# Raw Bass AdaLN block: batched novelty-gated attention, then a top-1 MoE that sorts tokens by expert through DRAM, with hand-placed semaphores on five engines

A Trainium2 kernel in raw Bass, reviewed for correctness before it was run.

## The reference

~~~python
import numpy as np
import jax
import jax.numpy as jnp
def _softmax(x, axis=-1):
    return jax.nn.softmax(x, axis=axis)
def _gelu(x):
    return jax.nn.gelu(x, approximate=True)
def _silu(x):
    return jax.nn.silu(x)
def _sigmoid(x):
    return jax.nn.sigmoid(x)
def _layernorm(x, axis=-1, eps=1e-05):
    m = jnp.mean(x, axis=axis, keepdims=True)
    v = jnp.var(x, axis=axis, keepdims=True)
    return (x - m) / jnp.sqrt(v + eps)
def _scatter_add(tgt, idx, src, axis=0):
    return tgt.at[idx].add(src)
def _segment_sum(src, seg, n):
    return jax.ops.segment_sum(src, seg, n)
kernel_name = 'mk_adaln_d1_jaxref_r8_53580a'
def setup_inputs(seed: int=0):
    np.random.seed(seed)
    _w = jnp.asarray
    def _L0_attn_setup():
        import math
        import jax, jax.numpy as jnp
        import numpy as np
        B, T, D = (8, 256, 128)
        def _gelu(x):
            c = math.sqrt(2.0 / math.pi)
            return 0.5 * x * (1.0 + jnp.tanh(c * (x + 0.044715 * x * x * x)))
        def _normalize(x, axis):
            n = jnp.linalg.norm(x, axis=axis, keepdims=True)
            return x / jnp.maximum(n, 1e-12)
        key = jax.random.key(seed)
        k1, k2 = jax.random.split(key)
        x = jax.random.normal(k1, (B, T, D), dtype=jnp.float32)
        ema_out = _normalize(jax.random.normal(k2, (D,), dtype=jnp.float32), 0)[..., 0] if False else None
        ema = jax.random.normal(k2, (D,), dtype=jnp.float32)
        ema = ema / jnp.maximum(jnp.linalg.norm(ema), 1e-12)
        return {'x': x, 'ema_out': ema, 'logit_decay': jnp.float32(math.log(0.9 / 0.1)), 'log_tau': jnp.float32(math.log(2.0)), 'log_blend': jnp.float32(math.log(0.3 / 0.7)), 'logit_blend_seq': jnp.float32(0.0)}
    _L0_attn_in = _L0_attn_setup()
    def _L0_ffn_setup():
        import jax, jax.numpy as jnp
        import numpy as np
        D_MODEL = 128
        D_FF = 512
        N_EXPERTS = 8
        INIT_SCALE = 0.1
        def _trunc_normal(key, shape, std):
            return std * jax.random.truncated_normal(key, -2.0, 2.0, shape, dtype=jnp.float32)
        key = jax.random.key(seed)
        ks = jax.random.split(key, 5)
        x = jax.random.normal(ks[0], (4, 128, D_MODEL), dtype=jnp.float32)
        router_W = _trunc_normal(ks[1], (D_MODEL, N_EXPERTS), INIT_SCALE / np.sqrt(D_MODEL))
        router_b = jnp.zeros((N_EXPERTS,), dtype=jnp.float32)
        W1 = _trunc_normal(ks[2], (N_EXPERTS, D_MODEL, D_FF), INIT_SCALE / np.sqrt(D_MODEL))
        b1 = jnp.zeros((N_EXPERTS, D_FF), dtype=jnp.float32)
        W2 = _trunc_normal(ks[3], (N_EXPERTS, D_FF, D_MODEL), INIT_SCALE / np.sqrt(D_FF))
        b2 = jnp.zeros((N_EXPERTS, D_MODEL), dtype=jnp.float32)
        return {'x': x, 'router_W': router_W, 'router_b': router_b, 'W1': W1, 'b1': b1, 'W2': W2, 'b2': b2}
    _L0_ffn_in = _L0_ffn_setup()
    _L0_c = _w((lambda *s: np.random.randn(*s).astype(np.float32) * 0.05)(4, 128))
    _L0_wmod = _w((lambda *s: np.random.randn(*s).astype(np.float32) * 0.05)(128, 6 * 128) * 128 ** (-0.5))
    _d = {'L0_attn_x': _L0_attn_in['x'], 'L0_attn_ema_out': _L0_attn_in['ema_out'], 'L0_attn_logit_decay': _L0_attn_in['logit_decay'], 'L0_attn_log_tau': _L0_attn_in['log_tau'], 'L0_attn_log_blend': _L0_attn_in['log_blend'], 'L0_attn_logit_blend_seq': _L0_attn_in['logit_blend_seq'], 'L0_ffn_router_W': _L0_ffn_in['router_W'], 'L0_ffn_router_b': _L0_ffn_in['router_b'], 'L0_ffn_W1': _L0_ffn_in['W1'], 'L0_ffn_b1': _L0_ffn_in['b1'], 'L0_ffn_W2': _L0_ffn_in['W2'], 'L0_ffn_b2': _L0_ffn_in['b2'], 'L0_c': _L0_c, 'L0_wmod': _L0_wmod}
    _x0 = _d['L0_attn_x']
    _d['L0_attn_x'] = jax.random.normal(jax.random.fold_in(jax.random.key(seed), 1), (4, 1024, 128), dtype=_x0.dtype)
    del _x0
    return _d
def reference(L0_attn_x, L0_attn_ema_out, L0_attn_logit_decay, L0_attn_log_tau, L0_attn_log_blend, L0_attn_logit_blend_seq, L0_ffn_router_W, L0_ffn_router_b, L0_ffn_W1, L0_ffn_b1, L0_ffn_W2, L0_ffn_b2, L0_c, L0_wmod):
    def _L0_attn_ref(x, ema_out, logit_decay, log_tau, log_blend, logit_blend_seq):
        import math
        import jax, jax.numpy as jnp
        import numpy as np
        B, T, D = (8, 256, 128)
        def _gelu(x):
            c = math.sqrt(2.0 / math.pi)
            return 0.5 * x * (1.0 + jnp.tanh(c * (x + 0.044715 * x * x * x)))
        def _normalize(x, axis):
            n = jnp.linalg.norm(x, axis=axis, keepdims=True)
            return x / jnp.maximum(n, 1e-12)
        Bx, Tx, Dx = x.shape
        tau = jnp.exp(log_tau)
        alpha = jax.nn.sigmoid(log_blend)
        w_seq = jax.nn.sigmoid(logit_blend_seq)
        out = _gelu(x)
        out_norm = _normalize(out, -1)
        ema_norm = ema_out / jnp.maximum(jnp.linalg.norm(ema_out), 1e-12)
        ema_sim = jnp.einsum('btd,d->bt', out_norm, ema_norm)
        sim_mat = jnp.einsum('btd,bsd->bts', out_norm, out_norm)
        causal = jnp.tril(jnp.ones((Tx, Tx), dtype=bool), k=-1)
        sim_past = jnp.where(causal[None], sim_mat, -2.0)
        seq_sim = jnp.max(sim_past, axis=-1)
        has_past = (jnp.arange(Tx) > 0)[None, :]
        seq_sim = jnp.where(has_past, seq_sim, ema_sim)
        familiarity = w_seq * seq_sim + (1.0 - w_seq) * ema_sim
        novelty = jnp.exp(-tau * familiarity)
        gate = 1.0 - alpha + alpha * novelty
        return out * gate[..., None]
    def _L0_ffn_ref(x, router_W, router_b, W1, b1, W2, b2):
        import jax, jax.numpy as jnp
        import numpy as np
        D_MODEL = 128
        D_FF = 512
        N_EXPERTS = 8
        INIT_SCALE = 0.1
        def _trunc_normal(key, shape, std):
            return std * jax.random.truncated_normal(key, -2.0, 2.0, shape, dtype=jnp.float32)
        logits = jnp.einsum('bsd,de->bse', x.astype(jnp.float32), router_W) + router_b
        probs = jax.nn.softmax(logits, axis=-1)
        top1 = jnp.argmax(probs, axis=-1)
        mask = jax.nn.one_hot(top1, N_EXPERTS, dtype=x.dtype)
        gates = mask * probs.astype(x.dtype)
        h = jax.nn.relu(jnp.einsum('bsd,edf->besf', x, W1) + b1[:, None, :])
        y = jnp.einsum('besf,efd->besd', h, W2) + b2[:, None, :]
        out = jnp.einsum('bse,besd->bsd', gates, y)
        return out
    x = L0_attn_x
    mod = (_silu(L0_c) @ L0_wmod).reshape(L0_c.shape[0], 6, 1, -1)
    sa, ca, ga, sb, cb, gb = (mod[:, 0], mod[:, 1], mod[:, 2], mod[:, 3], mod[:, 4], mod[:, 5])
    ga = (2 * (ga >= 0) - 1) * jnp.maximum(jnp.abs(ga), 0.25)
    gb = (2 * (gb >= 0) - 1) * jnp.maximum(jnp.abs(gb), 0.25)
    h = _layernorm(x, axis=-1) * (1 + ca) + sa
    x = x + ga * _L0_attn_ref(h, L0_attn_ema_out, L0_attn_logit_decay, L0_attn_log_tau, L0_attn_log_blend, L0_attn_logit_blend_seq)
    h = _layernorm(x, axis=-1) * (1 + cb) + sb
    x = x + gb * _L0_ffn_ref(h, L0_ffn_router_W, L0_ffn_router_b, L0_ffn_W1, L0_ffn_b1, L0_ffn_W2, L0_ffn_b2)
    return x
_drawn_inputs = setup_inputs
def setup_inputs(seed=0):
    import zlib
    import numpy as np
    out = dict(_drawn_inputs(seed))
    spreads = {'L0_ffn_router_b': (0.0, 0.8), 'L0_ffn_b1': (0.0, 0.8), 'L0_ffn_b2': (0.0, 0.8)}
    factors = {'L0_attn_ema_out': 8.0, 'L0_ffn_router_W': 8.0, 'L0_ffn_W1': 8.0, 'L0_ffn_W2': 8.0}
    for name, (base, spread) in spreads.items():
        noise = np.random.default_rng([zlib.crc32(name.encode()), seed]).standard_normal(out[name].shape)
        drawn = base * np.exp(spread * noise) if base else spread * noise
        out[name] = jnp.asarray(drawn.astype(out[name].dtype))
    for name, factor in factors.items():
        out[name] = (out[name] * factor).astype(out[name].dtype)
    return out
~~~

## The kernel

A first version; none has passed the check yet.

The kernel computes the whole layer in fp32. For each of four batches it runs modulated layernorm, tanh-GELU, causal maximum similarity and the gated residual, with the previous batch's router work interleaved. Each token row (h2, x1, scaled gate, token number) is scattered to a DRAM region for its expert. A table of at most 39 tiles then drives a four-stage expert pipeline over six slots, in which only the chosen expert's weights are used. Results return to token order through an indirect store that drops padding rows by its bounds check.

~~~python
import concourse.bass as bass
from concourse import mybir
from contextlib import ExitStack
f32, bf16, i32 = mybir.dt.float32, mybir.dt.bfloat16, mybir.dt.int32
ALU = mybir.AluOpType
ACT = mybir.ActivationFunctionType
AX = mybir.AxisListType
B, T, D = 4, 1024, 128
P = 128
NT = T // P
E, F = 8, 512
FC = F // P
TOKENS = B * T
TILES = (TOKENS + E * (P - 1)) // P
REGION = TOKENS + P
DUMMY = TILES - TOKENS // P
H2, X1, GG, TOK = 0, D, 2 * D, 3 * D
ROW = 3 * D + 4
LN_EPS = 1e-5
GELU_A = 0.044715
GELU_C = 0.7978845608028654
MASKED = -4.0
SLOTS = 6
SA, CA, GA, SB, CB, GB = range(6)
def wait_for(eng, sem, value):
    if not (isinstance(value, int) and value <= 0):
        eng.wait_ge(sem, value)
def build(nc, x_d, ema_d, decay_d, tau_d, blend_d, seq_d, rw_d, rb_d, w1_d, b1_d, w2_d, b2_d, c_d, wmod_d, out_d):
    ctx = ExitStack()
    with ctx:
        def sb(name, shape, dt=f32):
            return ctx.enter_context(nc.sbuf_tensor(name, shape, dt))
        def sem(name):
            return ctx.enter_context(nc.semaphore(name))
        rows_d = nc.dram_tensor("expert_rows", [E * REGION + DUMMY * P, ROW], f32, kind="Internal").ap()
        out_rows = out_d.rearrange("b t d -> (b t) d")
        ident = sb("ident", [P, P])
        ident_h = sb("ident_h", [P, P], bf16)
        mask_h = sb("mask_h", [P, P], bf16)
        before_h = sb("before_h", [P, P], bf16)
        ones_h = sb("ones_h", [P, P], bf16)
        ones = sb("ones", [P, P])
        minus_half = sb("minus_half", [P, NT])
        exp_less8 = sb("exp_less8", [P, NT, E])
        exp_base = sb("exp_base", [P, NT, E])
        row128 = sb("row128", [1, E, TOKENS // P])
        upto = sb("upto", [1, E, E])
        tile_no = sb("tile_no", [1, TILES, E])
        tok_no = sb("tok_no", [P, B * NT], i32)
        pad_row = sb("pad_row", [P, ROW])
        w1 = sb("w1", [P, E * F])
        w2 = sb("w2", [P, E * FC * D])
        b1 = sb("b1", [P, E * F])
        b2 = sb("b2", [P, E * D])
        rw = sb("rw", [P, E])
        rb = sb("rb", [P, E])
        wmod = sb("wmod", [P, 6 * D])
        mods = sb("mods", [P, B, 6, D])
        c4 = sb("c4", [B, D])
        sil = sb("sil", [P, 4, B])
        sil_b = sb("sil_b", [P, B, P])
        ema = sb("ema", [P, 4])
        scal = sb("scal", [P, 3])
        scal2 = sb("scal2", [P, 8])
        gsign = sb("gsign", [P, 2, D])
        gabs = sb("gabs", [P, 2, D])
        gmag = sb("gmag", [P, 2, D])
        xa = sb("xa", [P, NT, D])
        xr = sb("xr", [P, NT, D])
        st1 = sb("st1", [P, NT, 6])
        mv1 = sb("mv1", [P, NT, 2])
        var1 = sb("var1", [P, NT])
        rstd1 = sb("rstd1", [P, NT])
        nbias1 = sb("nbias1", [P, NT])
        xn1 = sb("xn1", [P, NT, D])
        hm1 = sb("hm1", [P, NT, D])
        h1 = sb("h1", [P, NT, D])
        sq = sb("sq", [P, NT, D])
        wg = sb("wg", [P, NT, D])
        th = sb("th", [P, NT, D])
        out2 = sb("out2", [P, NT, D])
        og = sb("og", [P, NT, D])
        junk = sb("junk", [P, NT, D])
        ss = sb("ss", [P, NT])
        ssc = sb("ssc", [P, NT])
        rn = sb("rn", [P, NT])
        on = sb("on", [P, NT, D])
        onT = sb("onT", [P, T])
        mx = sb("mx", [P, NT])
        fam1 = sb("fam1", [P, NT])
        fam = sb("fam", [P, NT])
        nov = sb("nov", [P, NT])
        gate = sb("gate", [P, NT])
        rows = sb("rows", [P, NT, ROW])
        st2 = sb("st2", [P, NT, 6])
        mv2 = sb("mv2", [P, NT, 2])
        var2 = sb("var2", [P, NT])
        rstd2 = sb("rstd2", [P, NT])
        nbias2 = sb("nbias2", [P, NT])
        xn2 = sb("xn2", [P, NT, D])
        hm2 = sb("hm2", [P, NT, D])
        h2T = sb("h2T", [P, T])
        lg = sb("lg", [P, NT, E])
        lmax = sb("lmax", [P, NT])
        lz = sb("lz", [P, NT, E])
        lexp = sb("lexp", [P, NT, E])
        lsum = sb("lsum", [P, NT])
        top = sb("top", [P, NT])
        cand = sb("cand", [P, NT, E])
        cmin = sb("cmin", [P, NT])
        hot = sb("hot", [P, NT, E], bf16)
        hot_new = sb("hot_new", [P, E])
        hot_sum = sb("hot_sum", [P, E], bf16)
        placed = sb("placed", [P, NT, E])
        placed2 = sb("placed2", [P, NT, E])
        posf = sb("posf", [P, NT])
        pos = sb("pos", [P, NT], i32)
        cnt = sb("cnt", [1, E])
        cmp1 = sb("cmp1", [1, E, TOKENS // P])
        ntile = sb("ntile", [1, E])
        cum = sb("cum", [1, E, E])
        tend = sb("tend", [1, E])
        past = sb("past", [1, TILES, E])
        past_n = sb("past_n", [1, TILES, E])
        ek = sb("ek", [1, TILES])
        skipped = sb("skipped", [1, TILES])
        rk = sb("rk", [1, TILES])
        rk2 = sb("rk2", [1, TILES])
        tile_exp = sb("tile_exp", [1, TILES], i32)
        tile_row = sb("tile_row", [1, TILES], i32)
        pad_at = sb("pad_at", [1, E], i32)
        tb = [sb(f"tb{s}", [P, ROW]) for s in range(SLOTS)]
        ob = [sb(f"ob{s}", [P, D]) for s in range(SLOTS)]
        h2s = [sb(f"h2s{s}", [P, P]) for s in range(2)]
        hid = [sb(f"hid{s}", [P, F]) for s in range(2)]
        hidT = [sb(f"hidT{s}", [P, F]) for s in range(2)]
        y1 = sb("y1", [P, D])
        y2 = sb("y2", [P, D])
        banks = ctx.enter_context(nc.psum_tensor("banks", [P, 8, 512], f32))
        p_turn = banks[:, 0:2, :].rearrange("p a n -> p (a n)")
        p_sim = [banks[:, 2:4, :].rearrange("p a n -> p (a n)"), banks[:, 4:6, :].rearrange("p a n -> p (a n)")]
        p_ema = banks[:, 6, 0:NT]
        p_logit = banks[:, 7, 0:NT * E].rearrange("p (t e) -> p t e", e=E)
        p_rank = banks[:, 7, NT * E:2 * NT * E].rearrange("p (t e) -> p t e", e=E)
        p_count = banks[:, 7, 0:E]
        p_h2T = [banks[:, a, 0:P] for a in (0, 1)]
        p_hid = [banks[:, a, :] for a in (2, 3)]
        p_hidT = [banks[:, a, :] for a in (4, 5)]
        p_y = [banks[:, a, 0:D] for a in (6, 7)]
        names = """ld_xa ld_xr ld_c ld_wmod ld_small ld_ema ld_w1 ld_w2 ld_b dummy_out pads_out rows_out
            pool_own consts ema_sq ema_ss ema_cl ema_rn ema_n c_T c_exp c_sil mod_ps mod_sb mods_ok scal_e scal_ok dve_prep
            bn1 mv1_d var1_d pw1 nb1 xn1_d hm1_d h1_d sq_d wg_d th_d out2_d og_d ss_d ssc_d pwn on_d
            tr1 onT_d ema_d2 sim_d mx_d fam1_d fam_d nov_d gate_d x1_d bn2 mv2_d var2_d pw2 nb2 xn2_d hm2_d h2_d
            tr2 h2T_d rt_d lg_d lmax_d lz_d lexp_d lsum_d top_d cand_d cmin_d hot_d rank_d hotn_d hots_d pl_d pl2_d posf_d pos_d
            gg_d tok_d cnt_d tab_own table_d
            t_h2T t_h2s t_hid t_hidb t_hidT t_hidr t_y t_y1 t_y2 t_fin""".split()
        S = {n: sem(n) for n in names}
        loaded = [sem(f"loaded{s}") for s in range(SLOTS)]
        stored = [sem(f"stored{s}") for s in range(SLOTS)]
        block = ctx.enter_context(nc.Block())
        def mod(b, which):
            return mods[:, b, which:which + 1, :].to_broadcast([P, NT, D]) if isinstance(b, int) else \
                mods[:, bass.ds(b, 1), which, :].to_broadcast([P, NT, D])
        def per_tile(col):
            return col.unsqueeze(2).to_broadcast([P, NT, D])
        def per_exp(col):
            return col.unsqueeze(2).to_broadcast([P, NT, E])
        def tile_at(i, j, d):
            q = 3 + j - d
            return 6 * i + q, q % SLOTS, i + q // SLOTS
        def steps(eng, step):
            for j in range(3, 6):
                step(-1, j)
            with eng.Fori(0, (TILES - 3) // SLOTS) as i:
                for j in range(SLOTS):
                    step(i, j)
            for j in range(3):
                step((TILES - 3) // SLOTS, j)
        def lives(i, j, d):
            n = tile_at(i, j, d)[0]
            return not isinstance(n, int) or 0 <= n < TILES
        def batches(eng, step):
            step(0)
            with eng.Fori(1, B - 1) as b:
                step(b)
            step(B - 1)
        def is_first(b):
            return isinstance(b, int) and b == 0
        def is_last(b):
            return isinstance(b, int) and b == B - 1
        @block.sync
        def _(sp):
            sp.dma_start(c4[:, :], c_d).then_inc(S["ld_c"], 16)
            sp.dma_start(xa[:, :, :], x_d[0].rearrange("(t p) d -> p t d", p=P)).then_inc(S["ld_xa"], 16)
            sp.dma_start(wmod[:, :], wmod_d).then_inc(S["ld_wmod"], 16)
            sp.dma_start(xr[:, :, :], x_d[0].rearrange("(t p) d -> p t d", p=P)).then_inc(S["ld_xr"], 16)
            sp.wait_ge(S["consts"], 1)
            sp.dma_start(rows_d[E * REGION:E * REGION + DUMMY * P, :].rearrange("(j p) c -> p j c", p=P),
                         pad_row[:, :].unsqueeze(1).to_broadcast([P, DUMMY, ROW])).then_inc(S["dummy_out"], 16)
            def step(b):
                src = x_d[b + 1] if isinstance(b, int) else x_d[bass.ds(b + 1, 1)].squeeze(0)
                src = src.rearrange("(t p) d -> p t d", p=P)
                sp.wait_ge(S["xn1_d"], 8 * b + 8)
                sp.dma_start(xa[:, :, :], src).then_inc(S["ld_xa"], 16)
                sp.wait_ge(S["x1_d"], 8 * b + 8)
                sp.dma_start(xr[:, :, :], src).then_inc(S["ld_xr"], 16)
            step(0)
            with sp.Fori(1, B - 1) as b:
                step(b)
            sp.wait_ge(S["table_d"], 1)
            for e in range(E):
                at = sp.value_load(pad_at[0:1, e:e + 1], min_val=0, max_val=E * REGION - P)
                sp.dma_start(rows_d[bass.ds(at, P), :], pad_row[:, :]).then_inc(S["pads_out"], 16)
            sp.wait_ge(S["rows_out"], 16 * B * NT)
            sp.wait_ge(S["pads_out"], 16 * E)
            sp.wait_ge(S["dummy_out"], 16)
            def load(n, slot, rnd):
                wait_for(sp, stored[slot], 16 * rnd if isinstance(rnd, int) and rnd <= 0 else rnd * 16)
                at = sp.value_load(tile_row[0:1, n:n + 1] if isinstance(n, int) else tile_row[0:1, bass.ds(n, 1)],
                                   min_val=0, max_val=E * REGION + (DUMMY - 1) * P)
                sp.dma_start(tb[slot][:, :], rows_d[bass.ds(at, P), :]).then_inc(loaded[slot], 16)
            steps(sp, lambda i, j: load(*tile_at(i, j, 0)) if lives(i, j, 0) else None)
            for slot in range(SLOTS):
                sp.wait_ge(stored[slot], 16 * ((TILES - 1 - slot) // SLOTS + 1))
        @block.gpsimd
        def _(pool):
            own = [0]
            def chain(ins):
                own[0] += 1
                ins.then_inc(S["pool_own"], 1)
                pool.wait_ge(S["pool_own"], own[0])
            chain(pool.memset(pad_row[:, :], 0.0))
            pool.memset(pad_row[:, TOK:TOK + 1].bitcast(i32), 1 << 20).then_inc(S["consts"], 1)
            pool.memset(minus_half[:, :], -0.5)
            chain(pool.memset(ones[:, :], 1.0))
            chain(pool.memset(ident[:, :], 0.0))
            pool.affine_select(out=ident[:, :], in_=ident[:, :], compare_op=ALU.not_equal, fill=1.0, base=0,
                               pattern=[[-1, P]], channel_multiplier=1).then_inc(S["consts"], 1)
            chain(pool.memset(ident_h[:, :], 0.0))
            chain(pool.memset(mask_h[:, :], 0.0))
            chain(pool.memset(before_h[:, :], 1.0))
            chain(pool.memset(ones_h[:, :], 1.0))
            pool.affine_select(out=ident_h[:, :], in_=ident_h[:, :], compare_op=ALU.not_equal, fill=1.0, base=0,
                               pattern=[[-1, P]], channel_multiplier=1).then_inc(S["consts"], 1)
            pool.affine_select(out=mask_h[:, :], in_=mask_h[:, :], compare_op=ALU.is_gt, fill=MASKED, base=0,
                               pattern=[[-1, P]], channel_multiplier=1).then_inc(S["consts"], 1)
            pool.affine_select(out=before_h[:, :], in_=before_h[:, :], compare_op=ALU.is_gt, fill=0.0, base=0,
                               pattern=[[1, P]], channel_multiplier=-1).then_inc(S["consts"], 1)
            chain(pool.memset(hot_sum[:, :], 0.0))
            def pow_half(out, in_, done):
                pool.tensor_tensor(out, in_, minus_half[:, 0:in_.shape[1]], ALU.pow).then_inc(done, 1)
            pool.wait_ge(S["var1_d"], 1)
            pow_half(rstd1[:, :], var1[:, :], S["pw1"])
            pool.wait_ge(S["ema_cl"], 1)
            pow_half(ema[:, 3:4], ema[:, 2:3], S["ema_rn"])
            big = dict(channel_multiplier=0, base=0, allow_small_or_imprecise_dtypes=True)
            pool.iota(exp_less8[:, :, :], [[0, NT], [1, E]], **{**big, "base": -E}).then_inc(S["consts"], 1)
            pool.iota(exp_base[:, :, :], [[0, NT], [REGION, E]], **big).then_inc(S["consts"], 1)
            pool.iota(row128[:, :, :], [[0, E], [P, TOKENS // P]], **big).then_inc(S["consts"], 1)
            pool.iota(tile_no[:, :, :], [[1, TILES], [0, E]], **big).then_inc(S["consts"], 1)
            pool.iota(tok_no[:, :], [[P, B * NT]], base=0, channel_multiplier=1).then_inc(S["consts"], 1)
            chain(pool.memset(upto[:, :, :], 1.0))
            pool.affine_select(out=upto[:, :, :], in_=upto[:, :, :], compare_op=ALU.is_ge, fill=0.0, base=0,
                               pattern=[[1, E], [-1, E]], channel_multiplier=0).then_inc(S["consts"], 1)
            def shift1(b):
                pool.wait_ge(S["hm1_d"], b + 1)
                if not is_first(b):
                    pool.wait_ge(S["out2_d"], b)
                pool.tensor_tensor(h1[:, :, :], hm1[:, :, :], mod(b, SA), ALU.add).then_inc(S["h1_d"], 1)
            def scatter(b):
                pool.wait_ge(S["tok_d"], b + 1)
                pool.wait_ge(S["gg_d"], NT * b + NT)
                pool.wait_ge(S["h2_d"], b + 1)
                pool.wait_ge(S["pos_d"], b + 1)
                for t in range(NT):
                    pool.indirect_dma_start(rows_d[:, :], bass.IndirectOffsetOnAxis(ap=pos[:, t:t + 1], axis=0),
                                            rows[:, t, :], None).then_inc(S["rows_out"], 16)
            shift1(0)
            def step(b):
                pool.wait_ge(S["ssc_d"], b + 1)
                if not is_first(b):
                    pool.wait_ge(S["on_d"], b)
                pow_half(rn[:, :], ssc[:, :], S["pwn"])
                if not is_first(b):
                    pool.wait_ge(S["x1_d"], 8 * b)
                pool.tensor_tensor(og[:, :, :], out2[:, :, :], mod(b, GA), ALU.mult).then_inc(S["og_d"], 1)
                if not is_last(b):
                    pool.wait_ge(S["var1_d"], b + 2)
                    pool.wait_ge(S["xn1_d"], 8 * b + 8)
                    pow_half(rstd1[:, :], var1[:, :], S["pw1"])
                if not is_first(b):
                    scatter(b - 1)
                if not is_last(b):
                    shift1(b + 1)
                pool.wait_ge(S["var2_d"], b + 1)
                pow_half(rstd2[:, :], var2[:, :], S["pw2"])
                pool.wait_ge(S["hm2_d"], b + 1)
                pool.tensor_tensor(rows[:, :, H2:H2 + D], hm2[:, :, :], mod(b, SB), ALU.add).then_inc(S["h2_d"], 1)
            batches(pool, step)
            scatter(B - 1)
            def put(i, j):
                if not lives(i, j, 3):
                    return
                n, slot, rnd = tile_at(i, j, 3)
                pool.wait_ge(S["t_fin"], n + 1)
                pool.indirect_dma_start(out_rows, bass.IndirectOffsetOnAxis(ap=tb[slot][:, TOK:TOK + 1].bitcast(i32), axis=0),
                                        ob[slot][:, :], None, bounds_check=TOKENS - 1, oob_is_err=False)\
                    .then_inc(stored[slot], 16)
            steps(pool, put)
        @block.scalar
        def _(act):
            act.dma_start(scal[:, 0:1], tau_d.unsqueeze(0).to_broadcast([P, 1])).then_inc(S["ld_small"], 16)
            act.dma_start(scal[:, 1:2], blend_d.unsqueeze(0).to_broadcast([P, 1])).then_inc(S["ld_small"], 16)
            act.dma_start(scal[:, 2:3], seq_d.unsqueeze(0).to_broadcast([P, 1])).then_inc(S["ld_small"], 16)
            act.dma_start(ema[:, 0:1], ema_d.unsqueeze(1)).then_inc(S["ld_ema"], 16)
            act.dma_start(rw[:, :], rw_d).then_inc(S["ld_small"], 16)
            act.dma_start(rb[:, :], rb_d.unsqueeze(0).to_broadcast([P, E])).then_inc(S["ld_small"], 16)
            act.wait_ge(S["c_T"], 1)
            act.activation(sil[:, 0, :], banks[:, 7, 0:B], ACT.Exp, scale=-1.0).then_inc(S["c_exp"], 1)
            act.wait_ge(S["ld_small"], 80)
            act.activation(scal2[:, 0:1], scal[:, 0:1], ACT.Exp).then_inc(S["scal_e"], 1)
            act.activation(scal2[:, 1:3], scal[:, 1:3], ACT.Exp, scale=-1.0).then_inc(S["scal_e"], 1)
            def normed(b, src, out, rstd, nbias, ready, done, used):
                act.wait_ge(ready, b + 1)
                if not is_first(b):
                    act.wait_ge(used, b)
                for t in range(NT):
                    act.activation(out[:, t, :], src(t), ACT.Identity, bias=nbias[:, t:t + 1],
                                   scale=rstd[:, t:t + 1]).then_inc(done, 1)
            def normed1(b):
                normed(b, lambda t: xa[:, t, :], xn1, rstd1, nbias1, S["nb1"], S["xn1_d"], S["hm1_d"])
            def mods_out(b):
                act.wait_ge(S["mod_ps"], b + 1)
                act.activation(mods[:, b, :, :].rearrange("p a d -> p (a d)"), p_sim[b % 2][:, 0:6 * D], ACT.Copy)\
                   .then_inc(S["mod_sb"], 1)
            mods_out(0)
            normed1(0)
            for b in range(1, B):
                mods_out(b)
            act.dma_start(w1[:, :].rearrange("p (e f) -> p e f", e=E), w1_d.rearrange("e d f -> d e f")).then_inc(S["ld_w1"], 16)
            act.dma_start(w2[:, :].rearrange("p (e c d) -> p e c d", e=E, c=FC),
                          w2_d.rearrange("e (c p) d -> p e c d", p=P)).then_inc(S["ld_w2"], 16)
            act.dma_start(b1[:, :], b1_d.rearrange("e f -> (e f)").unsqueeze(0).to_broadcast([P, E * F])).then_inc(S["ld_b"], 16)
            act.dma_start(b2[:, :], b2_d.rearrange("e d -> (e d)").unsqueeze(0).to_broadcast([P, E * D])).then_inc(S["ld_b"], 16)
            def router_exp(b):
                act.wait_ge(S["lz_d"], b + 1)
                act.activation(lexp[:, :, :], lz[:, :, :], ACT.Exp).then_inc(S["lexp_d"], 1)
            def row_gates(b):
                act.wait_ge(S["top_d"], b + 1)
                src = mods[:, b, GB, :] if isinstance(b, int) else mods[:, bass.ds(b, 1), GB, :].squeeze(1)
                for t in range(NT):
                    act.activation(rows[:, t, GG:GG + D], src, ACT.Copy, scale=top[:, t:t + 1]).then_inc(S["gg_d"], 1)
                toks = tok_no[:, b * NT:b * NT + NT] if isinstance(b, int) else tok_no[:, bass.ds(b * NT, NT)]
                act.activation(rows[:, :, TOK:TOK + 1].bitcast(i32).squeeze(2), toks, ACT.Copy).then_inc(S["tok_d"], 1)
            def step(b):
                act.wait_ge(S["h1_d"], b + 1)
                if not is_first(b):
                    act.wait_ge(S["wg_d"], b)
                act.activation(sq[:, :, :], h1[:, :, :], ACT.Square).then_inc(S["sq_d"], 1)
                if not is_first(b):
                    router_exp(b - 1)
                act.wait_ge(S["wg_d"], b + 1)
                act.activation(th[:, :, :], wg[:, :, :], ACT.Tanh, scale=GELU_C * GELU_A).then_inc(S["th_d"], 1)
                act.wait_ge(S["out2_d"], b + 1)
                if not is_first(b):
                    act.wait_ge(S["ssc_d"], b)
                    act.wait_ge(S["ss_d"], 8 * b)
                for t in range(NT):
                    act.activation(junk[:, t, :], out2[:, t, :], ACT.Square, accum_out=ss[:, t:t + 1]).then_inc(S["ss_d"], 1)
                if not is_first(b):
                    row_gates(b - 1)
                for a in range(2):
                    act.wait_ge(S["tr1"], 2 * b + a + 1)
                    if a == 0 and not is_first(b):
                        act.wait_ge(S["sim_d"], 8 * b)
                    act.activation(onT[:, 512 * a:512 * a + 512], p_turn[:, 512 * a:512 * a + 512], ACT.Copy)\
                       .then_inc(S["onT_d"], 1)
                if not is_last(b):
                    normed1(b + 1)
                act.wait_ge(S["fam_d"], b + 1)
                act.activation(nov[:, :], fam[:, :], ACT.Exp, scale=scal2[:, 4:5]).then_inc(S["nov_d"], 1)
                normed(b, lambda t: rows[:, t, X1:X1 + D], xn2, rstd2, nbias2, S["nb2"], S["xn2_d"], S["hm2_d"])
                for a in range(2):
                    act.wait_ge(S["tr2"], 2 * b + a + 1)
                    if a == 0 and not is_first(b):
                        act.wait_ge(S["rt_d"], b)
                    act.activation(h2T[:, 512 * a:512 * a + 512], p_turn[:, 512 * a:512 * a + 512], ACT.Copy)\
                       .then_inc(S["h2T_d"], 1)
            act.wait_ge(S["scal_ok"], 1)
            batches(act, step)
            router_exp(B - 1)
            row_gates(B - 1)
            def tile_step(i, j):
                if lives(i, j, 0):
                    n, slot, _ = tile_at(i, j, 0)
                    act.wait_ge(S["t_h2T"], n + 1)
                    wait_for(act, S["t_hid"], n - 1)
                    act.activation(h2s[slot % 2][:, :], p_h2T[slot % 2], ACT.Copy).then_inc(S["t_h2s"], 1)
                if lives(i, j, 2):
                    n, slot, _ = tile_at(i, j, 2)
                    act.wait_ge(S["t_hidT"], n + 1)
                    wait_for(act, S["t_y"], n - 1)
                    act.activation(hidT[slot % 2][:, :], p_hidT[slot % 2], ACT.Relu).then_inc(S["t_hidr"], 1)
            steps(act, tile_step)
        @block.vector
        def _(dve):
            prep = [0]
            def chain(ins):
                prep[0] += 1
                ins.then_inc(S["dve_prep"], 1)
                dve.wait_ge(S["dve_prep"], prep[0])
            def stats(src, st, mv, var, done_bn, done_mv, done_var, b, used):
                for t in range(NT):
                    dve.bn_stats(st[:, t, :], src(t)).then_inc(done_bn, 1)
                dve.wait_ge(done_bn, 8 * b + 8)
                if not is_first(b):
                    dve.wait_ge(used, b)
                for t in range(NT):
                    dve.bn_aggr(mv[:, t, :], st[:, t, :]).then_inc(done_mv, 1)
                dve.wait_ge(done_mv, 8 * b + 8)
                dve.tensor_scalar(var[:, :], mv[:, :, 1], LN_EPS, None, ALU.add).then_inc(done_var, 1)
            def norm1(b):
                dve.wait_ge(S["ld_xa"], 16 * b + 16)
                stats(lambda t: xa[:, t, :], st1, mv1, var1, S["bn1"], S["mv1_d"], S["var1_d"], b, S["nb1"])
                dve.wait_ge(S["pw1"], b + 1)
                dve.scalar_tensor_tensor(nbias1[:, :], mv1[:, :, 0], -1.0, rstd1[:, :], ALU.mult, ALU.mult).then_inc(S["nb1"], 1)
            def scale1(b):
                dve.wait_ge(S["xn1_d"], 8 * b + 8)
                if not is_first(b):
                    dve.wait_ge(S["h1_d"], b)
                dve.tensor_tensor(hm1[:, :, :], xn1[:, :, :], mod(b, CA), ALU.mult).then_inc(S["hm1_d"], 1)
            def mods_fix(b):
                dve.wait_ge(S["mod_sb"], b + 1)
                c = mods[:, b, CA::3, :]
                g = mods[:, b, GA::3, :]
                dve.tensor_scalar(c, c, 1.0, None, ALU.add).then_inc(S["mods_ok"], 1)
                dve.tensor_scalar(gsign[:, :, :], g, 0.0, 2.0, ALU.is_ge, ALU.mult).then_inc(S["mods_ok"], 1)
                dve.scalar_tensor_tensor(gabs[:, :, :], g, -1.0, g, ALU.mult, ALU.max).then_inc(S["mods_ok"], 1)
                dve.wait_ge(S["mods_ok"], 6 * b + 3)
                dve.tensor_scalar(gmag[:, 0, :], gabs[:, 0, :], 0.25, 0.5, ALU.max, ALU.mult).then_inc(S["mods_ok"], 1)
                dve.tensor_scalar(gmag[:, 1, :], gabs[:, 1, :], 0.25, None, ALU.max).then_inc(S["mods_ok"], 1)
                dve.wait_ge(S["mods_ok"], 6 * b + 5)
                dve.scalar_tensor_tensor(g, gsign[:, :, :], -1.0, gmag[:, :, :], ALU.add, ALU.mult).then_inc(S["mods_ok"], 1)
                dve.wait_ge(S["mods_ok"], 6 * b + 6)
            dve.wait_ge(S["c_exp"], 1)
            chain(dve.tensor_scalar(sil[:, 1, :], sil[:, 0, :], 1.0, None, ALU.add))
            chain(dve.reciprocal(sil[:, 2, :], sil[:, 1, :]))
            chain(dve.tensor_tensor(sil[:, 3, :], sil[:, 2, :], banks[:, 7, 0:B], ALU.mult))
            dve.tensor_copy(sil_b[:, :, :], sil[:, 3, :].unsqueeze(2).to_broadcast([P, B, P])).then_inc(S["c_sil"], 1)
            norm1(0)
            dve.wait_ge(S["ld_ema"], 16)
            dve.tensor_tensor(ema[:, 1:2], ema[:, 0:1], ema[:, 0:1], ALU.mult).then_inc(S["ema_sq"], 1)
            mods_fix(0)
            scale1(0)
            dve.wait_ge(S["ema_ss"], 1)
            dve.tensor_scalar(ema[:, 2:3], banks[:, 6, 0:1], 1e-24, None, ALU.max).then_inc(S["ema_cl"], 1)
            for b in range(1, B):
                mods_fix(b)
            dve.wait_ge(S["scal_e"], 2)
            chain(dve.tensor_scalar(scal2[:, 4:5], scal2[:, 0:1], -1.0, None, ALU.mult))
            chain(dve.tensor_scalar(scal[:, 1:3], scal2[:, 1:3], 1.0, None, ALU.add))
            chain(dve.reciprocal(scal2[:, 5:7], scal[:, 1:3]))
            dve.tensor_scalar(scal[:, 1:3], scal2[:, 5:7], -1.0, 1.0, ALU.mult, ALU.add).then_inc(S["scal_ok"], 1)
            dve.wait_ge(S["ema_rn"], 1)
            dve.tensor_tensor(ema[:, 1:2], ema[:, 0:1], ema[:, 3:4], ALU.mult).then_inc(S["ema_n"], 1)
            alpha, w_seq, not_alpha, not_w = scal2[:, 5:6], scal2[:, 6:7], scal[:, 1:2], scal[:, 2:3]
            dve.wait_ge(S["scal_ok"], 1)
            dve.wait_ge(S["consts"], 11)
            def router_a(b):
                dve.wait_ge(S["rt_d"], b + 1)
                dve.tensor_tensor(lg[:, :, :], p_logit, rb[:, :].unsqueeze(1).to_broadcast([P, NT, E]), ALU.add)\
                   .then_inc(S["lg_d"], 1)
                dve.wait_ge(S["lg_d"], b + 1)
                dve.tensor_reduce(lmax[:, :], lg[:, :, :], AX.X, ALU.max).then_inc(S["lmax_d"], 1)
                dve.wait_ge(S["lmax_d"], b + 1)
                dve.tensor_tensor(lz[:, :, :], lg[:, :, :], per_exp(lmax[:, :]), ALU.subtract).then_inc(S["lz_d"], 1)
                dve.wait_ge(S["lz_d"], b + 1)
                dve.scalar_tensor_tensor(cand[:, :, :], lz[:, :, :], 0.0, exp_less8[:, :, :], ALU.is_equal, ALU.mult)\
                   .then_inc(S["cand_d"], 1)
                dve.wait_ge(S["cand_d"], b + 1)
                dve.tensor_reduce(cmin[:, :], cand[:, :, :], AX.X, ALU.min).then_inc(S["cmin_d"], 1)
                dve.wait_ge(S["cmin_d"], b + 1)
                dve.tensor_tensor(hot[:, :, :], exp_less8[:, :, :], per_exp(cmin[:, :]), ALU.is_equal).then_inc(S["hot_d"], 1)
            def router_b(b):
                dve.wait_ge(S["lexp_d"], b + 1)
                dve.tensor_reduce(lsum[:, :], lexp[:, :, :], AX.X, ALU.add).then_inc(S["lsum_d"], 1)
                dve.wait_ge(S["lsum_d"], b + 1)
                dve.reciprocal(top[:, :], lsum[:, :]).then_inc(S["top_d"], 1)
            def place(b):
                dve.wait_ge(S["rank_d"], b + 1)
                dve.tensor_tensor(placed[:, :, :], p_rank, exp_base[:, :, :], ALU.add).then_inc(S["pl_d"], 1)
                dve.tensor_reduce(hot_new[:, :], hot[:, :, :].rearrange("p t e -> p e t"), AX.X, ALU.add).then_inc(S["hotn_d"], 1)
                dve.wait_ge(S["pl_d"], b + 1)
                dve.tensor_tensor(placed2[:, :, :], placed[:, :, :], hot[:, :, :], ALU.mult).then_inc(S["pl2_d"], 1)
                dve.wait_ge(S["hotn_d"], b + 1)
                dve.tensor_tensor(hot_sum[:, :], hot_sum[:, :], hot_new[:, :], ALU.add).then_inc(S["hots_d"], 1)
                dve.wait_ge(S["pl2_d"], b + 1)
                dve.tensor_reduce(posf[:, :], placed2[:, :, :], AX.X, ALU.add).then_inc(S["posf_d"], 1)
                dve.wait_ge(S["posf_d"], b + 1)
                dve.tensor_copy(pos[:, :], posf[:, :]).then_inc(S["pos_d"], 1)
            def step(b):
                dve.wait_ge(S["sq_d"], b + 1)
                dve.scalar_tensor_tensor(wg[:, :, :], sq[:, :, :], 1.0 / GELU_A, h1[:, :, :], ALU.add, ALU.mult)\
                   .then_inc(S["wg_d"], 1)
                if not is_first(b):
                    router_a(b - 1)
                dve.wait_ge(S["th_d"], b + 1)
                if not is_first(b):
                    dve.wait_ge(S["og_d"], b)
                dve.scalar_tensor_tensor(out2[:, :, :], th[:, :, :], 1.0, h1[:, :, :], ALU.add, ALU.mult)\
                   .then_inc(S["out2_d"], 1)
                if not is_first(b):
                    router_b(b - 1)
                dve.wait_ge(S["ss_d"], 8 * b + 8)
                dve.tensor_scalar(ssc[:, :], ss[:, :], 4e-24, None, ALU.max).then_inc(S["ssc_d"], 1)
                if not is_first(b):
                    place(b - 1)
                if not is_last(b):
                    dve.wait_ge(S["ld_xa"], 16 * b + 32)
                    stats(lambda t: xa[:, t, :], st1, mv1, var1, S["bn1"], S["mv1_d"], S["var1_d"], b + 1, S["nb1"])
                dve.wait_ge(S["pwn"], b + 1)
                if not is_first(b):
                    dve.wait_ge(S["tr1"], 2 * b)
                dve.tensor_tensor(on[:, :, :], out2[:, :, :], per_tile(rn[:, :]), ALU.mult).then_inc(S["on_d"], 1)
                if not is_last(b):
                    dve.wait_ge(S["pw1"], b + 2)
                    dve.scalar_tensor_tensor(nbias1[:, :], mv1[:, :, 0], -1.0, rstd1[:, :], ALU.mult, ALU.mult)\
                       .then_inc(S["nb1"], 1)
                for t in range(NT):
                    dve.wait_ge(S["sim_d"], 8 * b + t + 1)
                    dve.tensor_reduce(mx[:, t:t + 1], p_sim[t % 2][:, 0:(t + 1) * P], AX.X, ALU.max).then_inc(S["mx_d"], 1)
                    if t == 3 and not is_last(b):
                        scale1(b + 1)
                dve.wait_ge(S["ema_d2"], b + 1)
                dve.wait_ge(S["mx_d"], 9 * b + 8)
                dve.tensor_copy(mx[0:1, 0:1], p_ema[0:1, 0:1]).then_inc(S["mx_d"], 1)
                dve.tensor_scalar(fam1[:, :], p_ema, not_w, None, ALU.mult).then_inc(S["fam1_d"], 1)
                dve.wait_ge(S["fam1_d"], b + 1)
                dve.wait_ge(S["mx_d"], 9 * b + 9)
                dve.scalar_tensor_tensor(fam[:, :], mx[:, :], w_seq, fam1[:, :], ALU.mult, ALU.add).then_inc(S["fam_d"], 1)
                dve.wait_ge(S["nov_d"], b + 1)
                dve.tensor_scalar(gate[:, :], nov[:, :], alpha, not_alpha, ALU.mult, ALU.add).then_inc(S["gate_d"], 1)
                dve.wait_ge(S["gate_d"], b + 1)
                dve.wait_ge(S["og_d"], b + 1)
                dve.wait_ge(S["ld_xr"], 16 * b + 16)
                if not is_first(b):
                    dve.wait_ge(S["rows_out"], 16 * NT * b)
                for t in range(NT):
                    dve.scalar_tensor_tensor(rows[:, t, X1:X1 + D], og[:, t, :], gate[:, t:t + 1], xr[:, t, :],
                                             ALU.mult, ALU.add).then_inc(S["x1_d"], 1)
                dve.wait_ge(S["x1_d"], 8 * b + 8)
                stats(lambda t: rows[:, t, X1:X1 + D], st2, mv2, var2, S["bn2"], S["mv2_d"], S["var2_d"], b, S["nb2"])
                dve.wait_ge(S["pw2"], b + 1)
                dve.scalar_tensor_tensor(nbias2[:, :], mv2[:, :, 0], -1.0, rstd2[:, :], ALU.mult, ALU.mult).then_inc(S["nb2"], 1)
                dve.wait_ge(S["xn2_d"], 8 * b + 8)
                dve.tensor_tensor(hm2[:, :, :], xn2[:, :, :], mod(b, CB), ALU.mult).then_inc(S["hm2_d"], 1)
            batches(dve, step)
            router_a(B - 1)
            router_b(B - 1)
            place(B - 1)
            own = [0]
            def tab(ins):
                own[0] += 1
                ins.then_inc(S["tab_own"], 1)
                dve.wait_ge(S["tab_own"], own[0])
            dve.wait_ge(S["cnt_d"], 1)
            tab(dve.tensor_copy(cnt[:, :], p_count[0:1, :]))
            tab(dve.tensor_tensor(cmp1[:, :, :], cnt[:, :].unsqueeze(2).to_broadcast([1, E, TOKENS // P]), row128[:, :, :], ALU.is_gt))
            tab(dve.tensor_reduce(ntile[:, :], cmp1[:, :, :], AX.X, ALU.add))
            tab(dve.tensor_tensor(cum[:, :, :], upto[:, :, :], ntile[:, :].unsqueeze(1).to_broadcast([1, E, E]), ALU.mult))
            tab(dve.tensor_reduce(tend[:, :], cum[:, :, :], AX.X, ALU.add))
            tab(dve.tensor_tensor(past[:, :, :], tile_no[:, :, :], tend[:, :].unsqueeze(1).to_broadcast([1, TILES, E]), ALU.is_ge))
            tab(dve.tensor_reduce(ek[:, :], past[:, :, :], AX.X, ALU.add))
            tab(dve.tensor_tensor(past_n[:, :, :], past[:, :, :], ntile[:, :].unsqueeze(1).to_broadcast([1, TILES, E]), ALU.mult))
            tab(dve.tensor_reduce(skipped[:, :], past_n[:, :, :], AX.X, ALU.add))
            tab(dve.tensor_tensor(rk[:, :], tile_no[:, :, 0], skipped[:, :], ALU.subtract))
            tab(dve.tensor_scalar(rk2[:, :], rk[:, :], float(P), None, ALU.mult))
            tab(dve.scalar_tensor_tensor(tile_row[:, :], ek[:, :], float(REGION), rk2[:, :], ALU.mult, ALU.add))
            tab(dve.tensor_scalar(tile_exp[:, :], ek[:, :], float(E - 1), None, ALU.min))
            dve.tensor_tensor(pad_at[:, :], cnt[:, :], exp_base[0:1, 0, :], ALU.add).then_inc(S["table_d"], 1)
            dve.wait_ge(S["table_d"], 1)
            dve.wait_ge(S["ld_b"], 32)
            def expert(n):
                return dve.value_load(tile_exp[0:1, n:n + 1] if isinstance(n, int) else tile_exp[0:1, bass.ds(n, 1)],
                                      min_val=0, max_val=E - 1)
            def tile_step(i, j):
                if lives(i, j, 1):
                    n, slot, _ = tile_at(i, j, 1)
                    e = expert(n)
                    dve.wait_ge(S["t_hid"], n + 1)
                    wait_for(dve, S["t_hidT"], n - 1)
                    dve.tensor_tensor(hid[slot % 2][:, :], p_hid[slot % 2], b1[:, bass.ds(e * F, F)], ALU.add)\
                       .then_inc(S["t_hidb"], 1)
                if lives(i, j, 3):
                    n, slot, _ = tile_at(i, j, 3)
                    e = expert(n)
                    dve.wait_ge(S["t_y"], n + 1)
                    dve.tensor_tensor(y1[:, :], p_y[slot % 2], b2[:, bass.ds(e * D, D)], ALU.add).then_inc(S["t_y1"], 1)
                    dve.wait_ge(S["t_y1"], n + 1)
                    dve.tensor_tensor(y2[:, :], y1[:, :], tb[slot][:, GG:GG + D], ALU.mult).then_inc(S["t_y2"], 1)
                    dve.wait_ge(S["t_y2"], n + 1)
                    dve.tensor_tensor(ob[slot][:, :], y2[:, :], tb[slot][:, X1:X1 + D], ALU.add).then_inc(S["t_fin"], 1)
            steps(dve, tile_step)
        @block.tensor
        def _(pe):
            pe.wait_ge(S["consts"], 2)
            pe.wait_ge(S["ld_c"], 16)
            pe.transpose(banks[:, 7, 0:B], c4[:, :], ident[0:B, 0:B]).then_inc(S["c_T"], 1)
            pe.wait_ge(S["c_sil"], 1)
            pe.wait_ge(S["ld_wmod"], 16)
            for b in range(B):
                if b >= 2:
                    pe.wait_ge(S["mod_sb"], b - 1)
                pe.matmul(p_sim[b % 2][:, 0:512], sil_b[:, b, :], wmod[:, 0:512], start=True, stop=True)
                pe.matmul(p_sim[b % 2][:, 512:6 * D], sil_b[:, b, :], wmod[:, 512:6 * D], start=True, stop=True)\
                  .then_inc(S["mod_ps"], 1)
                if b == 0:
                    pe.wait_ge(S["ema_sq"], 1)
                    pe.matmul(banks[:, 6, 0:1], ones[:, :], ema[:, 1:2], start=True, stop=True).then_inc(S["ema_ss"], 1)
            pe.wait_ge(S["consts"], 5)
            pe.wait_ge(S["ema_n"], 1)
            pe.wait_ge(S["mod_sb"], B)
            pe.wait_ge(S["ld_small"], 80)
            def turn(src, b, done, free, extra=None):
                for t in range(NT):
                    if t % 4 == 0:
                        wait_for(pe, free, 2 * b + t // 4 + (0 if extra is None else extra))
                    ins = pe.transpose(p_turn[:, t * P:(t + 1) * P], src(t), ident[:, :])
                    if t % 4 == 3:
                        ins.then_inc(done, 1)
            def rank(b):
                pe.wait_ge(S["hot_d"], b + 1)
                pe.wait_ge(S["lg_d"], b + 1)
                if not is_first(b):
                    pe.wait_ge(S["hots_d"], b)
                pe.matmul(p_rank, before_h[:, :], hot[:, :, :], start=True, stop=False)
                for t in range(NT - 1):
                    n = NT - 1 - t
                    pe.matmul(p_rank[:, t + 1:NT, :], ones_h[:, :], hot[:, t:t + 1, :].to_broadcast([P, n, E]),
                              start=False, stop=False)
                pe.matmul(p_rank, ones_h[:, :], hot_sum[:, :].unsqueeze(1).to_broadcast([P, NT, E]),
                          start=False, stop=True).then_inc(S["rank_d"], 1)
            def step(b):
                if not is_first(b):
                    rank(b - 1)
                pe.wait_ge(S["on_d"], b + 1)
                for t in range(NT):
                    if t % 4 == 0 and not is_first(b):
                        pe.wait_ge(S["h2T_d"], 2 * (b - 1) + t // 4 + 1)
                    ins = pe.transpose(p_turn[:, t * P:(t + 1) * P], on[:, t, :], ident[:, :])
                    if t % 4 == 3:
                        ins.then_inc(S["tr1"], 1)
                for t in range(NT):
                    if t >= 2:
                        pe.wait_ge(S["mx_d"], 9 * b + t - 1)
                    elif not is_first(b):
                        pe.wait_ge(S["mx_d"], 9 * (b - 1) + 7 + t)
                    if t % 4 == 0:
                        pe.wait_ge(S["onT_d"], 2 * b + t // 4 + 1)
                    mine = onT[:, t * P:(t + 1) * P]
                    n = (t + 1) * P
                    for c in range(0, n, 512):
                        m = min(512, n - c)
                        last = c + m == n
                        ins = pe.matmul(p_sim[t % 2][:, c:c + m], mine, onT[:, c:c + m], start=True, stop=not last)
                        if last:
                            ins = pe.matmul(p_sim[t % 2][:, n - P:n], ident_h[:, :], mask_h[:, :], start=False, stop=True)
                    ins.then_inc(S["sim_d"], 1)
                if not is_first(b):
                    pe.wait_ge(S["fam_d"], b)
                for t in range(NT):
                    ins = pe.matmul(p_ema[:, t:t + 1], onT[:, t * P:(t + 1) * P], ema[:, 1:2], start=True, stop=True)
                ins.then_inc(S["ema_d2"], 1)
                pe.wait_ge(S["h2_d"], b + 1)
                for t in range(NT):
                    if t % 4 == 0:
                        pe.wait_ge(S["onT_d"], 2 * b + t // 4 + 1)
                    ins = pe.transpose(p_turn[:, t * P:(t + 1) * P], rows[:, t, H2:H2 + D], ident[:, :])
                    if t % 4 == 3:
                        ins.then_inc(S["tr2"], 1)
                if not is_first(b):
                    pe.wait_ge(S["pl_d"], b)
                for t in range(NT):
                    if t % 4 == 0:
                        pe.wait_ge(S["h2T_d"], 2 * b + t // 4 + 1)
                    ins = pe.matmul(p_logit[:, t, :], h2T[:, t * P:(t + 1) * P], rw[:, :], start=True, stop=True)
                ins.then_inc(S["rt_d"], 1)
            batches(pe, step)
            rank(B - 1)
            pe.wait_ge(S["pl_d"], B)
            pe.wait_ge(S["hots_d"], B)
            pe.matmul(p_count, ones_h[:, :], hot_sum[:, :], start=True, stop=True).then_inc(S["cnt_d"], 1)
            pe.wait_ge(S["table_d"], 1)
            pe.wait_ge(S["ld_w1"], 16)
            pe.wait_ge(S["ld_w2"], 16)
            def expert(n):
                return pe.value_load(tile_exp[0:1, n:n + 1] if isinstance(n, int) else tile_exp[0:1, bass.ds(n, 1)],
                                     min_val=0, max_val=E - 1)
            def tile_step(i, j):
                if lives(i, j, 0):
                    n, slot, rnd = tile_at(i, j, 0)
                    pe.wait_ge(loaded[slot], (rnd + 1) * 16)
                    wait_for(pe, S["t_h2s"], n - 1)
                    pe.transpose(p_h2T[slot % 2], tb[slot][:, H2:H2 + D], ident[:, :]).then_inc(S["t_h2T"], 1)
                if lives(i, j, 1):
                    n, slot, _ = tile_at(i, j, 1)
                    e = expert(n)
                    pe.wait_ge(S["t_h2s"], n + 1)
                    wait_for(pe, S["t_hidb"], n - 1)
                    pe.matmul(p_hid[slot % 2], h2s[slot % 2][:, :], w1[:, bass.ds(e * F, F)], start=True, stop=True)\
                      .then_inc(S["t_hid"], 1)
                if lives(i, j, 2):
                    n, slot, _ = tile_at(i, j, 2)
                    pe.wait_ge(S["t_hidb"], n + 1)
                    wait_for(pe, S["t_hidr"], n - 1)
                    for c in range(FC):
                        ins = pe.transpose(p_hidT[slot % 2][:, c * P:(c + 1) * P], hid[slot % 2][:, c * P:(c + 1) * P], ident[:, :])
                    ins.then_inc(S["t_hidT"], 1)
                if lives(i, j, 3):
                    n, slot, _ = tile_at(i, j, 3)
                    e = expert(n)
                    pe.wait_ge(S["t_hidr"], n + 1)
                    wait_for(pe, S["t_y1"], n - 1)
                    for c in range(FC):
                        ins = pe.matmul(p_y[slot % 2], hidT[slot % 2][:, c * P:(c + 1) * P],
                                        w2[:, bass.ds(e * FC * D + c * D, D)], start=(c == 0), stop=(c == FC - 1))
                    ins.then_inc(S["t_y"], 1)
            steps(pe, tile_step)
_INS = ["L0_attn_x", "L0_attn_ema_out", "L0_attn_logit_decay", "L0_attn_log_tau", "L0_attn_log_blend",
        "L0_attn_logit_blend_seq", "L0_ffn_router_W", "L0_ffn_router_b", "L0_ffn_W1", "L0_ffn_b1", "L0_ffn_W2",
        "L0_ffn_b2", "L0_c", "L0_wmod"]
def kernel(**inputs):
    import numpy as np
    import concourse.bacc as bacc
    from concourse.bass_utils import run_bass_kernel_spmd as run
    nc = bacc.Bacc("TRN2", target_bir_lowering=False, num_devices=1)
    arrays, args = {}, []
    for name in _INS:
        a = np.ascontiguousarray(inputs[name])
        a = a.reshape(a.shape or (1,))
        arrays[f"in_{name}"] = a
        args.append(nc.dram_tensor(f"in_{name}", a.shape, mybir.dt.from_np(a.dtype), kind="ExternalInput").ap())
    args.append(nc.dram_tensor("out_x", (B, T, D), f32, kind="ExternalOutput").ap())
    build(nc, *args)
    return run(nc, [arrays], core_ids=[0]).results[0]["out_x"]
~~~

## The check

The check is the build for the chip, then a run in the instruction-level simulator with its race detector on. The run must end, and the outputs must be finite and agree with the reference within bounds. The ways it can end:

A. it passes
B. a data race: two accesses to the same memory (SBUF, PSUM or DRAM) that nothing orders, a PSUM bank conflict among them
C. a semaphore race: a wait that different increments can meet, or an increment or clear that is not ordered with a wait and can change what the wait sees
D. deadlock or hang: instructions wait on each other for ever, whether the build finds the cycle, the simulator stops, or the run times out
E. NaN or inf turns up in an output or on the way
F. wrong values: finite, but they differ from the reference by more than the check allows
G. a read of memory that was never written or still holds another tile's data, or an access out of bounds
H. the build refuses the kernel: no space, an operand or instruction that the hardware rules do not allow, or a check of the builder such as low-precision accumulation
I. the chip stops the program with an error

## The review, before the run

**Tile counts.** `TILES` = 5112 // 128 = 39 and `DUMMY` = 7. At least 32 tiles are real, so a dummy tile's `rk` is at most 6, inside the dummy region. `steps` makes 3 + 36 + 3 steps. Depth 0 visits n = 0..41, with `lives` cutting at 38, and depth 3 ends at n = 38. Pads start at `cnt` and cover 128 rows, so every partial tile is filled. With cnt = 4096 they end exactly at `REGION`. Safe.

**Slots.** Load n waits for `stored[slot]` ≥ 16·rnd, which means tile n−6 has left `ob` and `tb`. The wait reaches DVE's next `ob` write through `loaded`, PE and `t_y`. The final waits are 7 stores for slots 0–2 and 6 for slots 3–5. Safe.

**Expert pipeline.** `p_h2T`, `h2s`, `p_hid`, `hid`, `p_hidT`, `hidT` and `p_y` alternate by n % 2, each guarded by a count of n−1 from its reader. Ordering PE, ACT and DVE step by step gives no cycle.

**PSUM.**
- `p_turn`: each half is released by `onT_d` or `h2T_d`.
- `p_sim`: the waits `9 * b + t - 1` and `9 * (b - 1) + 7 + t` match nine `mx_d` increments per batch.
- Bank 6: `p_ema` is released by `fam_d`.
- Bank 7 holds `p_logit`, `p_rank` and `p_count`. PE waits for `lg_d`/`hot_d` before rank and `pl_d` before logits, so no matmul meets a read. The rank group is not interrupted by another `start=True`.
- The mask matmul adds onto columns just written, so their bits are set.

**SBUF reuse across batches.** `xa`, `xr`, `rstd1`, `nbias1`, `h1`, `out2`, `og`, `on`, `rows`, `pos`, `top` and `hot_sum` were traced. Each is ordered directly or through another engine. For example, `rows` and `top` rest on `dve.wait_ge(S["rows_out"], 16 * NT * b)`. DVE read-after-write pairs carry waits.

**Shared semaphores.** `ld_small` 80 = 5 DMAs, `ld_b` 32 = 2, `pads_out` 128 = 8, and `consts` reaches 11. `rows_out` is waited on only at whole batches, when no later scatter can have been issued. Safe.

**Numerics.** GELU is kept doubled and the 0.5 is folded into GA, with `4e-24` matching. First-index argmax through `exp_less8` is right. bf16 holds only 0, 1, −4 and counts up to 32. Positions are exact in fp32.

**Space.** About 187 KB per partition, all eight PSUM banks, and 109 semaphores. It fits.

**Doubtful places.**
1. `wait_for(pe, S["t_y1"], n - 1)` is skipped only for Python integers. Inside `Fori`, depth 3 with j = 0 has n = 6i, so at i = 0 the register holds −1. A signed compare passes at once. An unsigned compare never passes and PE hangs. Every other looped wait is at least 0. No line closes this.
2. `ROW = 3 * D + 4`, but `rows` is written only in columns 0..384. Columns 385..387 are never written, and the scatter of `rows[:, t, :]` carries them as NaN to DRAM and on into `tb`. No compute instruction reads them, so values are unaffected. A finiteness or initialisation check on DMA data would stop the run.
3. Eight scatters of one batch are in flight together, the last batch's beside the pad writes. The output scatters also overlap. True rows are disjoint, so only a detector that charges the whole tensor to an indirect DMA would object.
4. Builder acceptance of `ACT.Copy` with a pointer scale, Pool `pow`, and dynamic matmul operands is likely but not shown.

The place that deserves the least trust is the wait of −1, followed by the three unwritten columns. Both are harmless under a plain reading of the values: a signed comparison, and NaN that is moved but never used.

A 0.34, B 0.12, C 0.01, D 0.18, E 0.13, F 0.02, G 0.10, H 0.09, I 0.01

Forecast: A

## The result

The version read memory that it had not written, or went out of bounds.

~~~text
RuntimeError: Attempt to read data for sbuf tensor rows (id: 63) accessed memory that's partially uninitialized
~~~

## The repair

A later version passed the same check. Against the failing version:

~~~diff
--- before.py
+++ after.py
@@ -153,7 +153,7 @@
             tr1 onT_d ema_d2 sim_d mx_d fam1_d fam_d nov_d gate_d x1_d bn2 mv2_d var2_d pw2 nb2 xn2_d hm2_d h2_d
             tr2 h2T_d rt_d lg_d lmax_d lz_d lexp_d lsum_d top_d cand_d cmin_d hot_d rank_d hotn_d hots_d pl_d pl2_d posf_d pos_d
             gg_d tok_d cnt_d tab_own table_d
-            t_h2T t_h2s t_hid t_hidb t_hidT t_hidr t_y t_y1 t_y2 t_fin""".split()
+            t_h2T t_h2s t_hid t_hidb t_hidT t_hidr t_y t_y1 t_y2 t_fin put_turn""".split()
         S = {n: sem(n) for n in names}
         loaded = [sem(f"loaded{s}") for s in range(SLOTS)]
         stored = [sem(f"stored{s}") for s in range(SLOTS)]
@@ -180,10 +180,8 @@
             n = tile_at(i, j, d)[0]
             return not isinstance(n, int) or 0 <= n < TILES
         def batches(eng, step):
-            step(0)
-            with eng.Fori(1, B - 1) as b:
+            for b in range(B):
                 step(b)
-            step(B - 1)
         def is_first(b):
             return isinstance(b, int) and b == 0
         def is_last(b):
@@ -204,8 +202,7 @@
                 sp.dma_start(xa[:, :, :], src).then_inc(S["ld_xa"], 16)
                 sp.wait_ge(S["x1_d"], 8 * b + 8)
                 sp.dma_start(xr[:, :, :], src).then_inc(S["ld_xr"], 16)
-            step(0)
-            with sp.Fori(1, B - 1) as b:
+            for b in range(B - 1):
                 step(b)
             sp.wait_ge(S["table_d"], 1)
             for e in range(E):
@@ -247,6 +244,7 @@
             pool.affine_select(out=before_h[:, :], in_=before_h[:, :], compare_op=ALU.is_gt, fill=0.0, base=0,
                                pattern=[[1, P]], channel_multiplier=-1).then_inc(S["consts"], 1)
             chain(pool.memset(hot_sum[:, :], 0.0))
+            chain(pool.memset(rows[:, :, TOK + 1:ROW], 0.0))
             def pow_half(out, in_, done):
                 pool.tensor_tensor(out, in_, minus_half[:, 0:in_.shape[1]], ALU.pow).then_inc(done, 1)
             pool.wait_ge(S["var1_d"], 1)
@@ -298,13 +296,15 @@
                 pool.tensor_tensor(rows[:, :, H2:H2 + D], hm2[:, :, :], mod(b, SB), ALU.add).then_inc(S["h2_d"], 1)
             batches(pool, step)
             scatter(B - 1)
+            last_row = pool.snap(TOKENS - 1)
             def put(i, j):
                 if not lives(i, j, 3):
                     return
                 n, slot, rnd = tile_at(i, j, 3)
                 pool.wait_ge(S["t_fin"], n + 1)
+                pool.sem_inc(S["put_turn"], 1)
                 pool.indirect_dma_start(out_rows, bass.IndirectOffsetOnAxis(ap=tb[slot][:, TOK:TOK + 1].bitcast(i32), axis=0),
-                                        ob[slot][:, :], None, bounds_check=TOKENS - 1, oob_is_err=False)\
+                                        ob[slot][:, :], None, bounds_check=last_row, oob_is_err=False)\
                     .then_inc(stored[slot], 16)
             steps(pool, put)
         @block.scalar
@@ -720,7 +720,7 @@
                     n, slot, _ = tile_at(i, j, 3)
                     e = expert(n)
                     pe.wait_ge(S["t_hidr"], n + 1)
-                    wait_for(pe, S["t_y1"], n - 1)
+                    wait_for(pe, S["t_y1"], n)
                     for c in range(FC):
                         ins = pe.matmul(p_y[slot % 2], hidT[slot % 2][:, c * P:(c + 1) * P],
                                         w2[:, bass.ds(e * FC * D + c * D, D)], start=(c == 0), stop=(c == FC - 1))
~~~

## Which parts matter

Each of these was run through the same check:

- the repair without its part at lines 183 to 186 (from `step(0)`) of the failing version: passed the check
- the repair without its part at lines 207 to 208 (from `step(0)`) of the failing version: passed the check
- only the part of the repair at lines 156 to 156 (from `t_h2T t_h2s t_hid t_hidb t_hidT t_hidr t_y t_y1 t_y2 t_fin""".split()`) of the failing version: read memory that it had not written, or went out of bounds, as before
- only the part of the repair at lines 183 to 186 (from `step(0)`) of the failing version: read memory that it had not written, or went out of bounds, as before
- only the part of the repair at lines 207 to 208 (from `step(0)`) of the failing version: read memory that it had not written, or went out of bounds, as before
- only the part of the repair at lines 301 to 301 (from `def put(i, j):`) of the failing version: read memory that it had not written, or went out of bounds, as before

## Why

`ROW = 3 * D + 4` makes each token row 388 words wide. The kernel fills only 385 of them:
- columns 0–127 by GpSimd's `rows[:, :, H2:H2 + D]`;
- columns 128–255 by VectorE's `rows[:, t, X1:X1 + D]`;
- columns 256–383 by ScalarE's `rows[:, t, GG:GG + D]`;
- column 384 by `rows[:, :, TOK:TOK + 1]`.

Nothing writes columns 385, 386 and 387. The scatter nevertheless takes the full row as its source, `rows[:, t, :], None`.

The first scatter is `scatter(0)`. GpSimd's `step(0)` skips it because `is_first(0)` is true. The loop `eng.Fori(1, B - 1)` has trips b = 1 and b = 2, and its first trip calls `scatter(b - 1)` with b − 1 = 0.

By then the waits on `tok_d`, `gg_d`, `h2_d` and `pos_d` have passed. `pos_d` also follows the `X1` writes in VectorE's order, so all four fields are present. Each of its eight indirect DMAs takes 128 × 388 = 49,664 words as its source, of which 128 × 3 = 384 were never written. That agrees with the message, which names `rows` and says "partially uninitialized".

The message names neither the instruction nor the columns. The code settles both by elimination. The other readers of `rows` are the statistics and the normalisation, which take `X1`, and the transposes, which take `H2`. All of them read only written columns.

The line of the repair that removes the fault is `chain(pool.memset(rows[:, :, TOK + 1:ROW], 0.0))`. It writes exactly columns 385–387 of all eight tiles. It stands earlier in GpSimd's own program than any scatter, and `chain` waits for it to complete. No later instruction overwrites those columns, so one memset serves all four batches.

It is a real cure for the unwritten read, because the bytes now have a defined value. No result depends on that value: from `tb`, the expert pipeline reads only `H2`, `GG`, `X1` and `TOK`. The memset was not run alone, nor was the repair run without it.

The runs of parts bear on several other lines:
- Unrolling `batches`, and unrolling the sync engine's loop, are each unnecessary. The repair passed with each one left out in turn, and each alone failed as before. Leaving out both together is not run.
- The semaphore name `put_turn` alone, and the line inserted before `def put(i, j):` alone, failed as before, so neither is enough.

Besides the memset, three edits have no run of their own: `pool.sem_inc(S["put_turn"], 1)`, `bounds_check=last_row`, and the wait on `t_y1` raised from `n - 1` to `n`. All three sit in the expert pipeline, which comes after the scatters, so they cannot remove this message. No shown line waits on `put_turn`.

The `t_y1` edit turns the looped wait value for n = 0 from −1 into 0. It also makes PE wait for tile n − 1, which is stricter than two alternating `p_y` banks need.

The failing run stopped at a scatter, before the expert pipeline. The evidence therefore does not settle whether a wait for −1, or the integer bounds check, would have caused a second failure. The smallest repair of this unwritten read in the diff is the memset alone (not run). Reducing `ROW` to `3 * D + 1` would also leave no unwritten column (not run).

## On a chip

By the code, this read would change no result on a chip: the three stray words of each row would be copied to DRAM and back into `tb`, and no instruction uses them there. The objection shown is the simulator's, to unwritten memory; no chip run is shown.

## The review in hindsight

The review named the cause and chose another letter. Its second doubtful place says that columns 385..387 "are never written" and that the scatter of `rows[:, t, :]` carries them. It even adds that "A finiteness or initialisation check on DMA data would stop the run."

The wrong step is the dismissal: "Both are harmless under a plain reading of the values", with "NaN that is moved but never used" as its reason. That no compute instruction reads these columns is right. The dismissal assumes that a read counts only when arithmetic uses the value. The source side of a DMA is itself a read of SBUF, and the simulator refused it there, before anything could be carried on. G received 0.10, less than the 0.13 given to E.

The code gave a plain contrast. `pad_row`, which has the same width, is cleared in full by `pool.memset(pad_row[:, :], 0.0)` before its DMAs. `rows` has no such line. With the unwritten columns counted and a full-row read quoted, the suspicion was confirmed, not closed.

The review ranked the wait of −1 above this place. The failing run never reached it, so that doubt remains undecided.

## What to carry to other kernels

When a buffer is padded beyond its fields, list the columns each writer covers and compare their union with the extent of every reader, DMA sources included. A DMA that moves a whole row reads its padding, and the simulator stops at that read even if nothing later uses the bytes. Clear the padding, ordered before the first transfer; once is enough where the buffer keeps its memory and nothing later overwrites the padding. Treat a found unwritten read of SBUF in a DMA's source as a failure of the check in itself, whatever happens to the value.
